# A change to a kernel

A Trainium2 kernel in Tile for eight cores. Each change is traced through the code before it is run; then its result is given, and at the end why.

## The inputs

From the reference program:

~~~python
kernel_name = 'mk_adaln_d1_jaxref_r4_da4f79'
~~~

The reference program's inputs, by name, type and shape, before any split over the cores:

~~~text
L0_attn_x: bfloat16 [4, 512, 512]
L0_attn_W_qkv: bfloat16 [1536, 512]
L0_attn_b_qkv: bfloat16 [1536]
L0_attn_W_out: bfloat16 [512, 512]
L0_attn_b_out: bfloat16 [512]
L0_ffn_Wg: bfloat16 [8, 512, 512]
L0_ffn_Wu: bfloat16 [8, 512, 512]
L0_ffn_Wd: bfloat16 [8, 512, 512]
L0_ffn_Ga: bfloat16 [2, 512, 64]
L0_ffn_Gb: bfloat16 [2, 64, 512]
L0_ffn_Ua: bfloat16 [2, 512, 64]
L0_ffn_Ub: bfloat16 [2, 64, 512]
L0_ffn_Da: bfloat16 [2, 512, 64]
L0_ffn_Db: bfloat16 [2, 64, 512]
L0_ffn_Wr: bfloat16 [512, 8]
L0_ffn_temperature: bfloat16 [1]
L0_c: bfloat16 [4, 512]
L0_wmod: bfloat16 [512, 3072]
~~~

## The kernel

This version passes the check below. Lines that stand in the diff are not repeated here, as marked.

~~~python
import math
import ml_dtypes
import numpy as np
from concourse import bass, mybir
from concourse.libnrt import get_dma_mask_from_physical, logical_to_physical_core_id, PhysicalAddress
F32 = mybir.dt.float32
BF = mybir.dt.bfloat16
F16 = mybir.dt.float16
ALU = mybir.AluOpType
ACT = mybir.ActivationFunctionType
AX = mybir.AxisListType
GROUPS = [list(range(8))]
def input_shard_spec():
    return {
        "L0_attn_x": (("core_a", "core_b"), None, None),
        "L0_c": (("core_a", "core_b"), None),
        "L0_attn_W_qkv": ("hbm", None),
        "L0_attn_b_qkv": ("hbm",),
    }
def _rank_pa(arm, r):
    base = arm.logical - arm.logical % 8
    phys = logical_to_physical_core_id(base + r, arm.node_id_4, trn_type="TRN2")
    return PhysicalAddress.from_phys(phys, node_id=arm.node_id_4)
def kernel(tc, ins, outs):
    nc = tc.nc
    out = outs[0]
    V, S, P, T = nc.vector, nc.scalar, nc.gpsimd, nc.tensor
    x = ins["L0_attn_x"]
    wq = ins["L0_attn_W_qkv"]
    bq = ins["L0_attn_b_qkv"]
    wo = ins["L0_attn_W_out"]
    bo = ins["L0_attn_b_out"]
    wmod = ins["L0_wmod"]
    cin = ins["L0_c"]
    pos = np.arange(512)[None, :]
    fr = 1.0 / 10000.0 ** (np.arange(0, 32, 2, dtype=np.float32) / 32)
    th = (fr.astype(np.float32)[:, None] * pos.astype(np.float32))
    cs, sn = np.cos(th), np.sin(th)
    cos32 = np.concatenate([cs, cs], 0)
    sin32 = np.concatenate([-sn, sn], 0)
    cosf = np.tile(cos32, (4, 1)).astype(np.float32)
    sinf = np.tile(sin32, (4, 1)).astype(np.float32)
    small = np.zeros((128, 16), np.float32)
    small[1, 0] = small[4, 0] = 1.0
    small[:, 1] = -0.5
    cf = np.concatenate([cosf, sinf, np.eye(128, dtype=np.float32), small], 1)
    cb = np.zeros((128, 128 * 5 + 16), np.float32)
    cb[:, 0:128] = np.eye(128)
    cb[:, 128:256] = np.where(np.arange(128)[None, :] > np.arange(128)[:, None], -30000.0, 0.0)
    cb[0::32, 256:384] = 1.0
# ... lines 51 to 61 stand in the diff
        wk_cm = tc.sbuf_pool(name="wk1", bufs=2)
# ... lines 63 to 83 stand in the diff
        nc.scalar.dma_start(out=tmpb[:], in_=ins["L0_ffn_temperature"].rearrange("(a n) -> a n", a=1).broadcast_to([128, 1]))
        wrt = per.tile([128, 4, 8], BF, name="wrt")
        nc.scalar.dma_start(out=wrt[:], in_=ins["L0_ffn_Wr"].rearrange("(k p) e -> p k e", p=128))
        pid = nc.sync.partition_id()
        xo = per.tile([128, 2, 512], BF, name="xo")
        nc.sync.dma_start(out=xo[:], in_=x[0, bass.ds((pid % 2) * 256, 256), :].rearrange("(i p) d -> p i d", p=128))
        ga_n = per.tile([128, 2, 4, 64], BF, name="ga_n")
        ua_n = per.tile([128, 2, 4, 64], BF, name="ua_n")
        da_n = per.tile([128, 2, 4, 64], BF, name="da_n")
        gb_t = per.tile([64, 2, 512], BF, name="gb_t")
        ub_t = per.tile([64, 2, 512], BF, name="ub_t")
        db_t = per.tile([64, 2, 512], BF, name="db_t")
        for t_, n_ in ((ga_n, "Ga"), (ua_n, "Ua"), (da_n, "Da")):
# ... lines 97 to 102 stand in the diff
                t_ = pool.tile([128, 4, 512], BF, name=f"{n_}{e}")
                eng.dma_start(out=t_[:], in_=ins["L0_ffn_" + n_][e].rearrange("(k p) f -> p k f", p=128))
                wts[n_, e] = t_[:]
        load_w(0, per, nc.sync)
        load_w(1, per, nc.sync)
        cosf_t, sinf_t = cft[:, 0:512], cft[:, 512:1024]
        idf, sml = cft[:, 1024:1152], cft[:, 1152:1168]
        idb, msk, sel = cbt[:, 0:128], cbt[:, 128:256], cbt[:, 256:384]
        selR, bsel = cbt[0:8, 384:512], cbt[0:1, 512:520]
        ones1 = per.tile([1, 128], BF, name="ones1")
# ... lines 113 to 120 stand in the diff
        gab = per.tile([128, 512], F32, name="gab")
        gbb = per.tile([128, 512], F32, name="gbb")
        ew = per.tile([128, 2, 8], F32, name="ew")
        if True:
            sg = at.tile([128, 4], F32, name="sg")
            S.activation(sg[:], ct[:], ACT.Tanh, scale=0.5)
            V.tensor_scalar(sg[:], sg[:], 0.5, 0.5, op0=ALU.mult, op1=ALU.add)
            sc = at.tile([128, 4], F32, name="sc")
            V.tensor_tensor(sc[:], sg[:], ct[:], op=ALU.mult)
            sc2 = at.tile([128, 4, 2], BF, name="sc2")
# ... lines 131 to 151 stand in the diff
            c8l = at1.tile([128, 4, 8], BF, name="c8l")
            V.memset(c8h[:], 0.0)
            V.memset(c8l[:], 0.0)
            for src, o in ((ca1[:], 0), (modc[:, 0, :], 3)):
                sb_ = src.unsqueeze(2).broadcast_to([128, 4, 3])
                V.tensor_copy(c8h[:, :, o:o + 3], sb_)
                V.tensor_tensor(c8l[:, :, o:o + 3], sb_, c8h[:, :, o:o + 3], op=ALU.subtract)
            st6 = at1.tile([128, 4, 6], F32, name="st6")
            mv = at.tile([128, 4, 2], F32, name="mv")
            for t in range(4):
                V.bn_stats(st6[:, t, :], xt[:, t, :])
                V.bn_aggr(mv[:, t, :], st6[:, t, :])
            ve = at.tile([128, 4], F32, name="ve")
            V.tensor_scalar(ve[:], mv[:, :, 1], 1e-5, None, op0=ALU.add)
            rst = at.tile([128, 4], F32, name="rst")
            P.tensor_tensor(rst[:], ve[:], sml[:, 1:2].broadcast_to([128, 4]), op=ALU.pow)
            std = at.tile([128, 4], F32, name="std")
            V.tensor_tensor(std[:], ve[:], rst[:], op=ALU.mult)
            ngm = at.tile([128, 4], F32, name="ngm")
            V.tensor_scalar(ngm[:], mv[:, :, 0], -1.0, None, op0=ALU.mult)
            f8 = at1.tile([128, 4, 8], BF, name="f8")
            for src, h0, h1, l0 in ((ngm, 0, 1, 2), (std, 3, 4, 5), (rst, 6, 6, 7)):
                V.tensor_copy(f8[:, :, h0], src[:])
                if h1 != h0:
                    V.tensor_copy(f8[:, :, h1], src[:])
                V.tensor_tensor(f8[:, :, l0], src[:], f8[:, :, h0], op=ALU.subtract)
            r8p = psT.tile([8, 512], BF, tag="t", name="r8p")
            for t in range(4):
                T.transpose(r8p[:, t * 128:(t + 1) * 128], f8[:, t, :], idb)
            rows8 = at1.tile([8, 512], BF, name="rows8")
            S.activation(rows8[:], r8p[:], ACT.Copy)
            rp = psA.tile([128, 512], F32, tag="a", name="rp")
            T.matmul(rp[:], selR, rows8[:], start=True, stop=True)
            cosR = at1.tile([128, 512], F32, name="cosR")
            sinR = at1.tile([128, 512], F32, name="sinR")
            V.tensor_tensor(cosR[:], rp[:], cosf_t, op=ALU.mult)
            V.tensor_tensor(sinR[:], rp[:], sinf_t, op=ALU.mult)
            xsh = [at1.tile([128, 512], BF, name=f"xsh{k}") for k in range(4)]
            xsl = [at1.tile([128, 512], BF, name=f"xsl{k}") for k in range(4)]
            for k in range(4):
                xp = psA.tile([128, 512], BF, tag="a", name="xp")
                for t in range(4):
                    T.transpose(xp[:, t * 128:(t + 1) * 128], xt[:, t, k * 128:(k + 1) * 128], idb)
                S.activation(xsh[k][:], xp[:], ACT.Copy, scale=ca1[:, k:k + 1])
                V.scalar_tensor_tensor(xsl[k][:], xp[:], ca1[:, k:k + 1], xsh[k][:], op0=ALU.mult, op1=ALU.subtract)
            wT = [at1.tile([128, 768], BF, name=f"wT{k}") for k in range(4)]
            for k in range(4):
                wp = psA.tile([128, 768], BF, tag="a", name="wp")
                for t in range(6):
                    T.transpose(wp[:, t * 128:(t + 1) * 128], wqn[:, t, k * 128:(k + 1) * 128], idb)
                S.activation(wT[k][:].rearrange("p (t h i) -> p t h i", t=3, h=8), wp[:].rearrange("p (h t i) -> p t h i", t=3, h=8), ACT.Copy)
            bqv = bqr[:].rearrange("p (h t i) -> p t h i", t=3, h=8)
            rowsC = at1.tile([8, 768], BF, name="rowsC")
            lv = sml[0:8, 0:1]
            lv2 = at.tile([8, 1], F32, name="lv2")
            V.tensor_scalar(lv2[:], lv, -2.0, 1.0, op0=ALU.mult, op1=ALU.add)
            for c0, c1 in ((0, 512), (512, 768)):
                up = psT.tile([8, 512], F32, tag="t", name="up")
                u_ = up[:, 0:c1 - c0]
                for k in range(4):
                    T.matmul(u_, c8h[:, k, :], wT[k][:, c0:c1], start=(k == 0), stop=False)
                    T.matmul(u_, c8l[:, k, :], wT[k][:, c0:c1], start=False, stop=False)
                T.matmul(u_, bsel, bqv[:, c0 // 256:c1 // 256], start=False, stop=True)
                uh = wk.tile([8, 512], BF, name="uh")
                S.activation(uh[:, 0:c1 - c0], u_, ACT.Copy)
                ut = wk.tile([8, 512], F32, name="ut")
                V.tensor_scalar(ut[:, 0:c1 - c0], uh[:, 0:c1 - c0], lv2[:], None, op0=ALU.mult)
# ... lines 219 to 226 stand in the diff
                for k in range(4):
                    T.matmul(pp[:], wT[k][:, hs], xsh[k][:], start=(k == 0), stop=False)
                    T.matmul(pp[:], wT[k][:, hs], xsl[k][:], start=False, stop=False)
                T.matmul(pp[:], rowsC[:, hs], rows8[:], start=False, stop=True)
                sh = wk.tile([128, 512], F32, tag="f2k", bufs=6, name="sh")
                V.stream_shuffle(sh[:], pp[:], swap)
                t1 = wk.tile([128, 512], F32, tag="f2k", bufs=6, name="t1")
                V.tensor_tensor(t1[:], pp[:], cosR[:], op=ALU.mult)
                t2 = wk.tile([128, 512], F32, tag="f2k", bufs=6, name="t2")
# ... lines 236 to 245 stand in the diff
                for k in range(4):
                    T.matmul(pp[:], xsh[k][:, ts], wT[k][:, 512:768], start=(k == 0), stop=False)
                    T.matmul(pp[:], xsl[k][:, ts], wT[k][:, 512:768], start=False, stop=False)
                T.matmul(pp[:], rows8[:, ts], rowsC[:, 512:768], start=False, stop=True)
# ... lines 250 to 340 stand in the diff
                V.tensor_scalar(sgn[:], modc[:, s_, :], 0.0, 2.0, op0=ALU.is_ge, op1=ALU.mult)
                V.tensor_scalar(sgn[:], sgn[:], -1.0, None, op0=ALU.add)
                ab = at.tile([128, 4], F32, name=f"ab{i_}")
                V.tensor_scalar(ab[:], modc[:, s_, :], -1.0, None, op0=ALU.mult)
                V.tensor_tensor(ab[:], ab[:], modc[:, s_, :], op=ALU.max)
                V.tensor_scalar(ab[:], ab[:], 0.25, None, op0=ALU.max)
                V.tensor_tensor(gcl[:, i_, :], ab[:], sgn[:], op=ALU.mult)
            onesf = at.tile([128, 128], F32, name="onesf")
            V.memset(onesf[:], 1.0)
            for i_, dst in ((0, gab), (1, gbb)):
                gp = psA.tile([128, 512], F32, tag="a", name="gp")
                for k in range(4):
                    dg = wk.tile([128, 128], F32, name="dg")
                    V.tensor_scalar(dg[:], idf, gcl[:, i_, k:k + 1], None, op0=ALU.mult)
                    T.matmul(gp[:, k * 128:(k + 1) * 128], onesf[:], dg[:], start=True, stop=True)
                S.activation(dst[:], gp[:], ACT.Copy)
            for k in range(4):
                wp = psA.tile([128, 512], BF, tag="a", name="wop")
# ... lines 359 to 374 stand in the diff
            cb1 = at.tile([128, 4], F32, name="cb1")
            V.tensor_scalar(cb1[:], modc[:, 4, :], 1.0, None, op0=ALU.add)
            for ib in range(2):
# ... lines 378 to 385 stand in the diff
                s6 = wk.tile([128, 6], F32, name="s6")
                V.bn_stats(s6[:], x1[:, ib, :])
                V.bn_aggr(mv2[:, ib, :], s6[:])
                V.tensor_scalar(ve2[:, ib:ib + 1], mv2[:, ib, 1:2], 1e-5, None, op0=ALU.add)
# ... lines 390 to 396 stand in the diff
                for k in range(4):
                    V.tensor_scalar(hf[:, k, :], tp[:, k * 128:(k + 1) * 128], cb1[:, k:k + 1], modc[:, 3, k:k + 1], op0=ALU.mult, op1=ALU.add)
                S.activation(h2h[:, :, isl], hf[:], ACT.Copy)
                V.tensor_tensor(h2l[:, :, isl], hf[:], h2h[:, :, isl], op=ALU.subtract)
            it = at.tile([128, 1], F32, name="it")
            V.tensor_copy(it[:], tmpb[:])
            V.reciprocal(it[:], it[:])
            lp = psT.tile([128, 2, 8], F32, tag="t", name="lp")
            for ib in range(2):
                isl = slice(ib * 128, ib * 128 + 128)
                for k in range(4):
                    T.matmul(lp[:, ib, :], h2h[:, k, isl], wrt[:, k, :], start=(k == 0), stop=False)
                    T.matmul(lp[:, ib, :], h2l[:, k, isl], wrt[:, k, :], start=False, stop=(k == 3))
            lg = at.tile([128, 2, 8], F32, name="lg")
            V.tensor_scalar(lg[:], lp[:], it[:], None, op0=ALU.mult)
            lo = 0.5 - math.log(4.0 / 3.0)
            llo = math.log(lo / (1.0 - lo))
            zn = at.tile([128, 2, 8], F32, name="zn")
            V.tensor_scalar(zn[:], lg[:], 0.0, None, op0=ALU.is_le)
            z2 = at.tile([128, 2, 8], F32, name="z2")
            V.tensor_scalar(z2[:], lg[:], llo, None, op0=ALU.is_ge)
            V.tensor_tensor(zn[:], zn[:], z2[:], op=ALU.mult)
            dd = at.tile([128, 2, 8], F32, name="dd")
            S.activation(dd[:], lg[:], ACT.Tanh, scale=0.5)
            V.tensor_scalar(dd[:], dd[:], 0.5, 0.5 - 1.0 / math.e, op0=ALU.mult, op1=ALU.add)
            S.activation(dd[:], dd[:], ACT.Abs)
            wz = at.tile([128, 2, 8], F32, name="wz")
            S.activation(wz[:], dd[:], ACT.Exp, scale=-10.0)
            V.tensor_tensor(wz[:], wz[:], zn[:], op=ALU.mult)
            fb = at.tile([128, 2, 8], F32, name="fb")
            S.activation(fb[:], dd[:], ACT.Exp, scale=-1.0 / 0.3)
            ws = at.tile([128, 2], F32, name="ws")
            V.reduce_sum(ws[:], wz[:], axis=AX.X)
            nz = at.tile([128, 2], F32, name="nz")
            V.tensor_scalar(nz[:], ws[:], 1e-8, None, op0=ALU.is_lt)
            fr_ = at.tile([128, 2, 8], F32, name="fr_")
            for ib in range(2):
                m8 = wk.tile([128, 8], F32, name="m8")
                V.max(m8[:], fb[:, ib, :])
                V.memset(m8[:, 2:8], -1.0)
                V.match_replace(fr_[:, ib, :], m8[:], fb[:, ib, :], 0.0)
            V.tensor_tensor(fb[:], fb[:], fr_[:], op=ALU.subtract)
            for ib in range(2):
                V.tensor_scalar(fb[:, ib, :], fb[:, ib, :], nz[:, ib:ib + 1], None, op0=ALU.mult)
                V.tensor_scalar(z2[:, ib, :], wz[:, ib, :], nz[:, ib:ib + 1], None, op0=ALU.mult)
            V.tensor_tensor(wz[:], wz[:], z2[:], op=ALU.subtract)
            V.tensor_tensor(wz[:], wz[:], fb[:], op=ALU.add)
            V.reduce_sum(ws[:], wz[:], axis=AX.X)
            V.tensor_scalar(ws[:], ws[:], 1e-8, None, op0=ALU.max)
            V.reciprocal(ws[:], ws[:])
            V.tensor_scalar(ws[:], ws[:], 0.5, None, op0=ALU.mult)
            for ib in range(2):
                V.tensor_scalar(ew[:, ib, :], wz[:, ib, :], ws[:, ib:ib + 1], None, op0=ALU.mult)
            for e in range(2):
                for an, bt, wt in ((ga_n, gb_t, "Wg"), (ua_n, ub_t, "Wu"), (da_n, db_t, "Wd")):
                    for k in range(4):
                        tp = psT.tile([64, 128], BF, tag="t", name="atp")
# ... lines 454 to 466 stand in the diff
                    for w_, p_ in ((wts["Wg", e], gp), (wts["Wu", e], up)):
                        for f in range(2):
# ... lines 469 to 504 stand in the diff
~~~

## The check

Each version is built for the chip and then run in the instruction-level simulator with its race detector on. The run must end, and the outputs must be finite and agree with the reference within bounds. A version can fail by a data race, a semaphore race, a deadlock, NaN or inf, wrong values, a read of memory that it has not written, or a refusal by the build. The simulator fills memory that was never written with NaN and refuses most reads of bytes that still belong to an earlier tile. Tile gives a tile its slot at its first write; tiles of one tag take their slots in the order in which the code first writes them, while other ready work may be reordered; a deadlock over slots is found when the kernel is built.

## Change 1, to the kernel above

~~~diff
--- before.py
+++ after.py
@@ -51,11 +51,14 @@
     cb[6:8, 384:512] = 1.0
     cb[0, 512 + 3:512 + 6] = 1.0
     cb[:, 528:656] = np.where(np.arange(128)[None, :] < np.arange(128)[:, None], -30000.0, 0.0)
+    dch = nc.inline_tensor(np.eye(128, dtype=np.float16), name="ch")
     dcf = nc.inline_tensor(cf, name="cf")
     dcb = nc.inline_tensor(cb.astype(ml_dtypes.bfloat16), name="cb")
-    with tc.sbuf_pool(name="per", bufs=1) as per, tc.psum_pool(name="psA", bufs=3) as psA, tc.psum_pool(name="psS", bufs=3) as psS, \
-            tc.psum_pool(name="psO", bufs=1) as psO, tc.psum_pool(name="psT", bufs=1) as psT:
-        wm = per.tile([128, 4, 6, 512], BF, name="wm")
+    with tc.sbuf_pool(name="per", bufs=1) as per, tc.psum_pool(name="psA", bufs=5) as psA, \
+            tc.psum_pool(name="psO", bufs=1) as psO, tc.psum_pool(name="psT", bufs=2) as psT, \
+            tc.sbuf_pool(name="at2", bufs=1) as at2:
+        wm25 = per.tile([128, 4, 4, 512], BF, name="wm25")
+        psS = psA
         at = per
         at1_cm = tc.sbuf_pool(name="at1", bufs=1)
         at1 = at1_cm.__enter__()
@@ -63,21 +66,25 @@
         wk = wk_cm.__enter__()
         xt = at1.tile([128, 4, 512], BF, name="xt")
         nc.sync.dma_start(out=xt[:], in_=x[0].rearrange("(t p) d -> p t d", p=128))
+        ct = per.tile([128, 4], BF, name="ct")
+        nc.scalar.dma_start(out=ct[:], in_=cin[0].rearrange("(k p) -> p k", p=128))
+        wm01 = at1.tile([128, 4, 2, 512], BF, name="wm01")
+        wmv = wmod.rearrange("(k p) (s c) -> p k s c", p=128, s=6)
+        nc.sync.dma_start(out=wm01[:], in_=wmv[:, :, 0:2, :])
         cbt = per.tile([128, 656], BF, name="cbt")
         nc.scalar.dma_start(out=cbt[:], in_=dcb[:, :])
-        ct = per.tile([128, 4], BF, name="ct")
-        nc.scalar.dma_start(out=ct[:], in_=cin[0].rearrange("(k p) -> p k", p=128))
-        wmv = wmod.rearrange("(k p) (s c) -> p k s c", p=128, s=6)
-        nc.sync.dma_start(out=wm[:, :, 0:2, :], in_=wmv[:, :, 0:2, :])
         wqn = at1.tile([128, 6, 512], BF, name="wqn")
         nc.scalar.dma_start(out=wqn[:], in_=wq.rearrange("(t p) d -> p t d", p=128))
         cft = per.tile([128, 1024 + 128 + 16], F32, name="cft")
         nc.sync.dma_start(out=cft[:], in_=dcf[:, :])
+        idht = per.tile([128, 128], F16, name="idht")
+        nc.scalar.dma_start(out=idht[:], in_=dch[:, :])
+        idh = idht[:]
         bqr = at1.tile([1, 768], BF, name="bqr")
         nc.scalar.dma_start(out=bqr[:], in_=bq.rearrange("(a n) -> a n", a=1))
         won = per.tile([128, 4, 512], BF, name="won")
         nc.sync.dma_start(out=won[:], in_=wo.rearrange("(t p) d -> p t d", p=128))
-        nc.sync.dma_start(out=wm[:, :, 2:6, :], in_=wmv[:, :, 2:6, :])
+        nc.sync.dma_start(out=wm25[:], in_=wmv[:, :, 2:6, :])
         bor = per.tile([1, 512], BF, name="bor")
         nc.scalar.dma_start(out=bor[:], in_=bo.rearrange("(a n) -> a n", a=1))
         tmpb = per.tile([128, 1], BF, name="tmpb")
@@ -97,6 +104,10 @@
             nc.sync.dma_start(out=t_[:], in_=ins["L0_ffn_" + n_].rearrange("e (k p) r -> p e k r", p=128))
         for t_, n_ in ((gb_t, "Gb"), (ub_t, "Ub"), (db_t, "Db")):
             nc.sync.dma_start(out=t_[:], in_=ins["L0_ffn_" + n_].rearrange("e r f -> r e f"))
+        big = nc.dram_tensor("big", [8, 256, 512], BF)
+        zt = per.tile([128, 512], BF, name="zt")
+        V.memset(zt[:], 0.0)
+        nc.sync.dma_start(out=big[:, :, :].rearrange("r (i p) d -> p (r i) d", p=128), in_=zt[:].unsqueeze(1).broadcast_to([128, 16, 512]))
         wts = {}
         def load_w(e, pool, eng):
             for n_ in ("Wg", "Wu", "Wd"):
@@ -113,8 +124,8 @@
         V.memset(ones1[:], 1.0)
         modc = per.tile([128, 6, 4], F32, name="modc")
         woT = [per.tile([128, 512], BF, name=f"woT{k}") for k in range(4)]
-        osend = [per.tile([128, 4, 128], F32, name=f"osend{g}") for g in range(2)]
-        orecv = [per.tile([128, 2, 256], F32, name=f"orecv{g}") for g in range(2)]
+        osend = [per.tile([128, 2, 2, 2, 128], BF, name=f"osend{g}") for g in range(2)]
+        orecv = [per.tile([128, 2, 512], BF, name=f"orecv{g}") for g in range(2)]
         x1 = per.tile([128, 2, 512], F32, name="x1")
         h2h = per.tile([128, 4, 256], BF, name="h2h")
         h2l = per.tile([128, 4, 256], BF, name="h2l")
@@ -131,21 +142,16 @@
             V.tensor_copy(sc2[:, :, 0], sc[:])
             V.tensor_tensor(sc2[:, :, 1], sc[:], sc2[:, :, 0], op=ALU.subtract)
             def mods(lo, hi):
+                wsrc, o_ = (wm01, 0) if lo == 0 else (wm25, 2)
                 mp = psT.tile([128, 6, 4, 2], F32, tag="t", name="mp")
                 for s_ in range(lo, hi):
                     for j in range(4):
                         for k in range(4):
-                            T.matmul(mp[:, s_, j, :], wm[:, k, s_, j * 128:(j + 1) * 128], sc2[:, k, :], start=(k == 0), stop=(k == 3))
+                            T.matmul(mp[:, s_, j, :], wsrc[:, k, s_ - o_, j * 128:(j + 1) * 128], sc2[:, k, :], start=(k == 0), stop=(k == 3))
                 mlo = at.tile([128, 6, 4], F32, name=f"mlo{lo}")
                 S.activation(mlo[:, lo:hi], mp[:, lo:hi, :, 1], ACT.Copy)
                 V.tensor_tensor(modc[:, lo:hi], mp[:, lo:hi, :, 0], mlo[:, lo:hi], op=ALU.add)
             mods(0, 2)
-            mods(2, 6)
-            wmw = wm[:].rearrange("p k s c -> p (k s c)").rearrange("p (e m k f) -> p e m k f", e=2, m=3, k=4)
-            for e in (6, 7):
-                for m_, n_ in enumerate(("Wg", "Wu", "Wd")):
-                    wts[n_, e] = wmw[:, e - 6, m_]
-                    nc.sync.dma_start(out=wts[n_, e], in_=ins["L0_ffn_" + n_][e].rearrange("(k p) f -> p k f", p=128))
             ca1 = at.tile([128, 4], F32, name="ca1")
             V.tensor_scalar(ca1[:], modc[:, 1, :], 1.0, None, op0=ALU.add)
             c8h = at1.tile([128, 4, 8], BF, name="c8h")
@@ -219,8 +225,7 @@
                 V.scalar_tensor_tensor(rowsC[:, c0:c1], u_, lv, ut[:, 0:c1 - c0], op0=ALU.mult, op1=ALU.add)
             swap = [(i + 16) % 32 for i in range(32)]
             qh, ql, kh, kl = {}, {}, {}, {}
-            vt = at1.tile([128, 4, 8, 65], F16, name="vt")
-            V.memset(vt[:, :, :, 64], 1.0)
+            vt = at2.tile([128, 4, 8, 64], F16, name="vt")
             def proj(g, t_, dh, dl):
                 pp = psA.tile([128, 512], F32, tag="a", name="pp")
                 hs = slice(t_ * 256 + g * 128, t_ * 256 + g * 128 + 128)
@@ -236,10 +241,10 @@
                 P.tensor_tensor(t2[:], sh[:], sinR[:], op=ALU.mult)
                 qr = wk.tile([128, 512], F32, tag="f2k", bufs=6, name="qr")
                 P.tensor_tensor(qr[:], t1[:], t2[:], op=ALU.add)
-                dh[g] = at1.tile([128, 512], BF, name=f"h{t_}{g}")
-                dl[g] = at1.tile([128, 512], BF, name=f"l{t_}{g}")
+                dh[g] = at2.tile([128, 512], BF, name=f"h{t_}{g}")
+                dl[g] = at2.tile([128, 512], BF, name=f"l{t_}{g}")
                 S.activation(dh[g][:], qr[:], ACT.Copy)
-                P.tensor_tensor(dl[g][:], qr[:], dh[g][:], op=ALU.subtract)
+                V.tensor_tensor(dl[g][:], qr[:], dh[g][:], op=ALU.subtract)
             def projv(t):
                 pp = psA.tile([128, 256], F32, tag="a", name="pv")
                 ts = slice(t * 128, (t + 1) * 128)
@@ -250,91 +255,103 @@
                 pv = pp[:].rearrange("p (h i) -> p h i", i=32)
                 S.activation(vt[:, t, :, 0:32], pv, ACT.Copy, scale=rst[:, t:t + 1])
                 V.scalar_tensor_tensor(vt[:, t, :, 32:64], pv, rst[:, t:t + 1], vt[:, t, :, 0:32], op0=ALU.mult, op1=ALU.subtract)
-            proj(0, 0, qh, ql)
-            proj(0, 1, kh, kl)
-            for t in range(4):
-                projv(t)
-            proj(1, 0, qh, ql)
-            proj(1, 1, kh, kl)
             isc = 1.0 / math.sqrt(32.0)
-            cm = tc.collective(replica_groups=GROUPS, shared_outs=[orecv[0][:], orecv[1][:]], sems=2)
-            cc = cm.__enter__()
-            for g in range(2):
-                nm = at1.tile([128, 4, 4, 32], BF, name=f"nm{g}")
-                P.memset(nm[:], 0.0)
-                mT = at1.tile([128, 512], BF, name=f"mT{g}")
-                for ib in range(4):
-                    n = (ib + 1) * 128
-                    isl = slice(ib * 128, n)
-                    mx = wk.tile([128, 4], F32, name="mx")
-                    for pr in range(2):
-                        sp = [psA.tile([128, 512], F32, tag="a", name="sp") for _ in range(2)]
-                        for q in range(2):
-                            T.matmul(sp[q][:, isl], idb, msk, start=True, stop=False, skip_group_check=True)
-                        for q in range(2):
-                            r = slice(32 * (2 * pr + q), 32 * (2 * pr + q) + 32)
-                            if ib:
-                                T.matmul(sp[q][:, 0:ib * 128], qh[g][r, isl], kh[g][r, 0:ib * 128], start=False, stop=False, skip_group_check=True)
-                            T.matmul(sp[q][:, isl], qh[g][r, isl], kh[g][r, isl], start=False, stop=True, skip_group_check=True)
-                        for q in range(2):
-                            hh = 2 * pr + q
-                            V.reduce_max(mx[:, hh:hh + 1], sp[q][:, 0:n], axis=AX.X)
-                    V.tensor_scalar(nm[:, ib, :, 0], mx[:], -1.0, None, op0=ALU.mult)
-                    tp = psT.tile([128, 128], BF, tag="t", name="tp")
-                    T.transpose(tp[:], nm[:, ib, :, :].rearrange("p a b -> p (a b)"), idb)
-                    V.tensor_copy(mT[:, isl], tp[:])
-                pts = {}
-                for pr in range(2):
-                    for jb in range(4):
-                        j0 = jb * 128
-                        sps = [psS.tile([128, 512], F32, tag="s", name="st") for _ in range(2)]
-                        ops = []
-                        for q in range(2):
-                            r = slice(32 * (2 * pr + q), 32 * (2 * pr + q) + 32)
-                            ops.append([(kh[g][r, j0:j0 + 128], qh[g][r, j0:512]), (kh[g][r, j0:j0 + 128], ql[g][r, j0:512]),
-                                        (kl[g][r, j0:j0 + 128], qh[g][r, j0:512]), (sel[r, :], mT[r, j0:512])])
-                        for q in range(2):
-                            T.matmul(sps[q][:, j0:j0 + 128], idb, cbt[:, 528:656], start=True, stop=False, skip_group_check=True)
-                        for m in range(4):
-                            for q in range(2):
-                                if jb < 3:
-                                    T.matmul(sps[q][:, j0 + 128:512], ops[q][m][0], ops[q][m][1][:, 128:], start=False, stop=(m == 3), skip_group_check=True)
-                                T.matmul(sps[q][:, j0:j0 + 128], ops[q][m][0], ops[q][m][1][:, 0:128], start=False, stop=(m == 3), skip_group_check=True)
-                        for q in range(2):
-                            hh = 2 * pr + q
-                            pt = wk.tile([128, 512], F16, tag=f"pt{jb}", bufs=4, name="pt")
-                            S.activation(pt[:, j0:512], sps[q][:, j0:512], ACT.Exp, scale=isc)
-                            pts[hh, jb] = pt
-                for ib in range(4):
-                    op = psO.tile([128, 4, 33], F32, tag="o", name="op")
-                    isl = slice(ib * 128, ib * 128 + 128)
-                    for hh in range(4):
-                        h = 4 * g + hh
-                        for jb in range(ib + 1):
-                            T.matmul(op[:, hh, 0:32], pts[hh, jb][:, isl], vt[:, jb, h, 0:32], start=(jb == 0), stop=False, skip_group_check=True)
-                            T.matmul(op[:, hh, 0:33], pts[hh, jb][:, isl], vt[:, jb, h, 32:65], start=False, stop=(jb == ib), skip_group_check=True)
-                    rc = wk.tile([128, 4], F32, name="rc")
-                    V.reciprocal(rc[:], op[:, :, 32])
-                    V.tensor_tensor(osend[g][:, ib, :].rearrange("p (h i) -> p h i", i=32), op[:, :, 0:32], rc[:].unsqueeze(2).broadcast_to([128, 4, 32]), op=ALU.mult)
+            def score(g, ib):
+                n = (ib + 1) * 128
+                isl = slice(ib * 128, n)
+                sp = [psA.tile([128, 512], F32, tag="a", name="sp") for _ in range(4)]
+                for q in range(4):
+                    T.matmul(sp[q][:, isl], idb, msk, start=True, stop=False, skip_group_check=True)
+                for m, (a_, b_) in enumerate(((qh, kh), (qh, kl), (ql, kh))):
+                    for q in range(4):
+                        r = slice(32 * q, 32 * q + 32)
+                        T.matmul(sp[q][:, 0:n], a_[g][r, isl], b_[g][r, 0:n], start=False, stop=(m == 2), skip_group_check=True)
+                mx = at2.tile([128, 4], F32, tag="mx", bufs=3, name="mx")
+                sm = at2.tile([128, 4], F32, tag="sm", bufs=3, name="sm")
+                pn = []
+                for q in range(4):
+                    V.reduce_max(mx[:, q:q + 1], sp[q][:, 0:n], axis=AX.X)
+                    V.tensor_scalar(mx[:, q:q + 1], mx[:, q:q + 1], -isc, None, op0=ALU.mult)
+                pf = []
+                for q in range(4):
+                    pf.append(at2.tile([128, 512], F32, tag="pf", bufs=8, name="pf"))
+                    S.activation(pf[q][:, 0:n], sp[q][:, 0:n], ACT.Exp, bias=mx[:, q:q + 1], scale=isc, accum_out=sm[:, q:q + 1])
+                V.reciprocal(sm[:], sm[:])
+                for q in range(4):
+                    p_ = at2.tile([128, 512], F16, tag="pn", bufs=8, name="pn")
+                    P.tensor_scalar(p_[:, 0:n], pf[q][:, 0:n], sm[:, q:q + 1], None, op0=ALU.mult)
+                    pn.append(p_)
+                return pn
+            def attend(g, ib, pn):
+                nb = ib + 1
+                hp = 8 // nb if nb < 3 else 2
+                hp = min(hp, 4)
+                op = psO.tile([128, 128], F32, tag="o", name="op")
+                pts = []
+                for q0 in range(0, 4, hp):
+                    tp = psT.tile([128, 1024], F16, tag="t", name="ptp")
+                    for q in range(q0, q0 + hp):
+                        for jb in range(nb):
+                            c_ = (q - q0) * nb + jb
+                            T.transpose(tp[:, c_ * 128:(c_ + 1) * 128], pn[q][:, jb * 128:(jb + 1) * 128], idh)
+                    pt = at2.tile([128, 1024], F16, tag="pt", bufs=3, name="pt")
+                    w_ = hp * nb * 128
+                    if (ib + q0 // 2) % 2:
+                        S.activation(pt[:, 0:w_], tp[:, 0:w_], ACT.Copy)
+                    else:
+                        V.tensor_copy(pt[:, 0:w_], tp[:, 0:w_])
+                    pts.append(pt)
+                for jb in range(nb):
+                    for hl in range(2):
+                        for q in range(4):
+                            c_ = (q % hp) * nb + jb
+                            T.matmul(op[32 * q:32 * q + 32, :], vt[:, jb, 4 * g + q, 32 * hl:32 * hl + 32], pts[q // hp][:, c_ * 128:(c_ + 1) * 128],
+                                     start=(jb == 0 and hl == 0), stop=(jb == nb - 1 and hl == 1), skip_group_check=True)
+                S.activation(osend[g][:, ib // 2, 0, ib % 2, :], op[:], ACT.Copy)
+                V.tensor_tensor(osend[g][:, ib // 2, 1, ib % 2, :], op[:], osend[g][:, ib // 2, 0, ib % 2, :], op=ALU.subtract)
+            def exchange(g):
                 for arm in tc.SwitchCoreId([mybir.EngineType.Pool], n=512):
                     par = arm.logical % 2
-                    tot = 0
                     for tgt in (0, 1):
                         pa = _rank_pa(arm, arm.logical % 8 - par + tgt)
                         mask = get_dma_mask_from_physical(arm.pa.phys, pa.phys)
-                        tot += 16
-                        cc.remote_dma(orecv[g][:, par, :], osend[g][:, 2 * tgt:2 * tgt + 2, :].rearrange("p a b -> p (a b)"),
+                        cc.remote_dma(orecv[g][:, par, :], osend[g][:, tgt].rearrange("p a b c -> p (a b c)"),
                                       remote_sem=cc.sems[g], pid=pa.pnc, routing_id=pa.rid, dma_engine_mask=mask)
+            proj(0, 0, qh, ql)
+            proj(0, 1, kh, kl)
+            order = [(g, ib) for g in range(2) for ib in (3, 2, 1, 0)]
+            cm = tc.collective(replica_groups=GROUPS, shared_outs=[orecv[0][:], orecv[1][:]], sems=2)
+            cc = cm.__enter__()
+            prev = None
+            for n_, (g, ib) in enumerate(order):
+                cur = (g, ib, score(g, ib))
+                if n_ == 0:
+                    for t in range(4):
+                        projv(t)
+                    proj(1, 0, qh, ql)
+                    proj(1, 1, kh, kl)
+                    wk_cm.__exit__(None, None, None)
+                    at1_cm.__exit__(None, None, None)
+                    late_cm = tc.sbuf_pool(name="late", bufs=1)
+                    late = late_cm.__enter__()
+                    wk_cm = tc.sbuf_pool(name="wk2", bufs=2)
+                    wk = wk_cm.__enter__()
+                    mods(2, 6)
+                if prev:
+                    attend(*prev)
+                    if prev[1] == 0:
+                        exchange(prev[0])
+                prev = cur
+            attend(*prev)
+            exchange(1)
+            for g in range(2):
                 cc.wait_inc(cc.sems[g], 32, acquire=[orecv[g][:]])
             cm.__exit__(None, None, None)
-            wk_cm.__exit__(None, None, None)
-            at1_cm.__exit__(None, None, None)
-            wk_cm = tc.sbuf_pool(name="wk2", bufs=2)
-            wk = wk_cm.__enter__()
-            late_cm = tc.sbuf_pool(name="late", bufs=1)
-            late = late_cm.__enter__()
-            for e in range(2, 6):
+            wts[("Wg", 6)], wts[("Wu", 6)], wts[("Wd", 6)] = (wm25[:].rearrange("p k s c -> p (k s c)")[:, 2048 * m_:2048 * m_ + 2048].rearrange("p (k f) -> p k f", k=4) for m_ in range(3))
+            for e in (2, 3, 4, 5, 7):
                 load_w(e, late, nc.sync)
+            for n_ in ("Wg", "Wu", "Wd"):
+                nc.sync.dma_start(out=wts[n_, 6], in_=ins["L0_ffn_" + n_][6].rearrange("(k p) f -> p k f", p=128))
             gcl = at.tile([128, 2, 4], F32, name="gcl")
             for i_, s_ in ((0, 2), (1, 5)):
                 sgn = at.tile([128, 4], F32, name=f"sgn{i_}")
@@ -359,16 +376,6 @@
                 for t in range(4):
                     T.transpose(wp[:, t * 128:(t + 1) * 128], won[:, t, k * 128:(k + 1) * 128], idb)
                 S.activation(woT[k][:], wp[:], ACT.Copy)
-            oth = [at.tile([128, 256], BF, name=f"oth{k}") for k in range(4)]
-            otl = [at.tile([128, 256], BF, name=f"otl{k}") for k in range(4)]
-            for g in range(2):
-                for s_ in range(2):
-                    k = 2 * s_ + g
-                    tp = psS.tile([128, 256], F32, tag="s", name="otp")
-                    for ib in range(2):
-                        T.transpose(tp[:, ib * 128:(ib + 1) * 128], orecv[g][:, s_, ib * 128:(ib + 1) * 128], idf)
-                    S.activation(oth[k][:], tp[:], ACT.Copy)
-                    V.tensor_tensor(otl[k][:], tp[:], oth[k][:], op=ALU.subtract)
             mv2 = at.tile([128, 2, 2], F32, name="mv2")
             ve2 = at.tile([128, 2], F32, name="ve2")
             rs2 = at.tile([128, 2], F32, name="rs2")
@@ -378,8 +385,8 @@
                 isl = slice(ib * 128, ib * 128 + 128)
                 pp = psA.tile([128, 512], F32, tag="a", name="po")
                 for k in range(4):
-                    T.matmul(pp[:], oth[k][:, isl], woT[k][:], start=(k == 0), stop=False)
-                    T.matmul(pp[:], otl[k][:, isl], woT[k][:], start=False, stop=False)
+                    T.matmul(pp[:], orecv[k % 2][:, k // 2, ib * 128:ib * 128 + 128], woT[k][:], start=(k == 0), stop=False)
+                    T.matmul(pp[:], orecv[k % 2][:, k // 2, 256 + ib * 128:256 + ib * 128 + 128], woT[k][:], start=False, stop=False)
                 T.matmul(pp[:], ones1[:], bor[:], start=False, stop=True)
                 V.tensor_tensor(x1[:, ib, :], pp[:], gab[:], op=ALU.mult)
                 V.tensor_tensor(x1[:, ib, :], x1[:, ib, :], xo[:, ib, :], op=ALU.add)
@@ -390,7 +397,7 @@
                 P.tensor_tensor(rs2[:, ib:ib + 1], ve2[:, ib:ib + 1], sml[:, 1:2], op=ALU.pow)
                 ln = wk.tile([128, 512], F32, name="ln")
                 V.tensor_scalar(ln[:], x1[:, ib, :], mv2[:, ib, 0:1], rs2[:, ib:ib + 1], op0=ALU.subtract, op1=ALU.mult)
-                tp = psS.tile([128, 512], F32, tag="s", name="ltp")
+                tp = psS.tile([128, 512], F32, tag="a", name="ltp")
                 for k in range(4):
                     T.transpose(tp[:, k * 128:(k + 1) * 128], ln[:, k * 128:(k + 1) * 128], idf)
                 hf = wk.tile([128, 4, 128], F32, name="hf")
@@ -454,13 +461,13 @@
                         T.transpose(tp[:], an[:, e, k, :], idb)
                         aT = wk.tile([64, 128], BF, name="aT")
                         V.tensor_copy(aT[:], tp[:])
-                        pp = psS.tile([128, 512], F32, tag="s", name="lr")
+                        pp = psS.tile([128, 512], F32, tag="a", name="lr")
                         T.matmul(pp[:], aT[:], bt[:, e, :], start=True, stop=True)
                         V.tensor_tensor(wts[wt, e][:, k, :], pp[:], wts[wt, e][:, k, :], op=ALU.add)
         acc = per.tile([128, 2, 512], F32, name="acc")
-        with tc.sbuf_pool(name="fw", bufs=2) as fw:
-            for e in (0, 6, 7, 1, 2, 3, 4, 5):
-                mid = fw.tile([128, 4, 256], BF, name="mid")
+        if True:
+            for e in (0, 1, 2, 3, 4, 5, 7, 6):
+                mid = at2.tile([128, 4, 256], BF, tag="pt", bufs=3, name="mid")
                 for f2 in range(2):
                     gp = psA.tile([128, 2, 256], F32, tag="a", name="g")
                     up = psA.tile([128, 2, 256], F32, tag="a", name="u")
@@ -469,36 +476,33 @@
                             ft = 2 * f2 + f
                             for k in range(4):
                                 T.matmul(p_[:, f, :], w_[:, k, ft * 128:(ft + 1) * 128], h2h[:, k, :], start=(k == 0), stop=(k == 3))
-                    th_ = fw.tile([128, 2, 256], F32, name="th_")
+                    th_ = at2.tile([128, 2, 256], F32, tag="pf", bufs=8, name="th_")
                     S.activation(th_[:], gp[:], ACT.Tanh, scale=0.5)
                     V.scalar_tensor_tensor(th_[:], th_[:], 1.0, gp[:], op0=ALU.add, op1=ALU.mult)
                     V.tensor_tensor(mid[:, 2 * f2:2 * f2 + 2, :], th_[:], up[:], op=ALU.mult)
                 for ib in range(2):
-                    dp = psS.tile([128, 512], F32, tag="s", name="d")
+                    dp = psS.tile([128, 512], F32, tag="a", name="d")
                     for k in range(4):
                         T.matmul(dp[:], mid[:, k, ib * 128:(ib + 1) * 128], wts["Wd", e][:, k, :], start=(k == 0), stop=(k == 3))
                     if e == 0:
                         V.tensor_scalar(acc[:, ib, :], dp[:], ew[:, ib, e:e + 1], None, op0=ALU.mult)
                     else:
                         V.scalar_tensor_tensor(acc[:, ib, :], dp[:], ew[:, ib, e:e + 1], acc[:, ib, :], op0=ALU.mult, op1=ALU.add)
-        big = late.tile([128, 8, 1024], BF, name="big")
-        P.memset(big[:], 0.0)
         y = per.tile([128, 1024], BF, name="y")
         for ib in range(2):
             V.tensor_tensor(acc[:, ib, :], acc[:, ib, :], gbb[:], op=ALU.mult)
             V.tensor_tensor(y[:, ib * 512:(ib + 1) * 512], acc[:, ib, :], x1[:, ib, :], op=ALU.add)
-        with tc.collective(replica_groups=GROUPS, shared_outs=[big[:]], sems=1, stream="out") as cc:
+        with tc.collective(replica_groups=GROUPS, shared_outs=[big[:, :, :]], sems=1, stream="out") as cc:
             for arm in tc.SwitchCoreId([mybir.EngineType.Pool], n=512):
                 r = arm.logical % 8
                 pa = _rank_pa(arm, 0)
                 mask = get_dma_mask_from_physical(arm.pa.phys, pa.phys)
-                cc.remote_dma(big[:, r, :], y[:], remote_sem=cc.sems[0], pid=pa.pnc, routing_id=pa.rid, dma_engine_mask=mask)
+                cc.remote_dma(big[r, :, :].rearrange("(i p) d -> p i d", p=128), y[:].rearrange("p (i d) -> p i d", i=2), remote_sem=cc.sems[0], pid=pa.pnc, routing_id=pa.rid, dma_engine_mask=mask)
                 if r == 0:
                     tot = 0
                     for s_ in range(8):
                         tot += bin(get_dma_mask_from_physical(_rank_pa(arm, s_).phys, pa.phys)).count("1")
-                    cc.wait_inc(cc.sems[0], tot, acquire=[big[:]])
-        ov = out.rearrange("b s d -> (b s) d").rearrange("(r i p) d -> p r i d", p=128, i=2)
-        nc.sync.dma_start(out=ov, in_=big[:].rearrange("p r (i d) -> p r i d", i=2))
+                    cc.wait_inc(cc.sems[0], tot, acquire=[big[:, :, :]])
+        nc.sync.dma_start(out=out.rearrange("b s d -> (b s d)").rearrange("(a n) -> a n", a=16), in_=big[:, :, :].rearrange("r t d -> (r t d)").rearrange("(a n) -> a n", a=16))
+        wk_cm.__exit__(None, None, None)
         late_cm.__exit__(None, None, None)
-        wk_cm.__exit__(None, None, None)
~~~

### Trace

1. Hunks in order.
 - Constants and pools: F16 identity `dch`; psA 5, psO 1, psT 2; new pool `at2`; `psS = psA`; `wm` becomes `wm25`.
 - Loads: `ct` earlier, `wm01` in at1, `idht` added.
 - DRAM `big` and its zeroing from `zt`.
 - `osend`/`orecv` become BF hi/lo pairs.
 - `mods` picks a source; `mods(2, 6)` and the e=6,7 loads move.
 - `vt` loses its ones column; q/k tiles go to at2; `dl` moves to Vector.
 - Attention becomes `score`, `attend`, `exchange`; the pool swap moves inside the first trip.
 - `late` loads 2,3,4,5,7; expert 6 goes into `wm25`.
 - `oth`/`otl` removed; `ltp`, `lr`, `d` use tag "a".
 - `mid`/`th_` borrow tags "pt"/"pf".
 - Output goes through DRAM `big`.

2. PSUM. 5+1+2 = 8 banks. Largest tiles: `ptp` [128,1024] F16 = 2048 B, `sp` 2048 B, `wp` 1536 B. Each fits one bank.

3. `mods`. lo=0 reads `wm01[:, k, s_ - 0]` for s=0,1; lo=2 reads `wm25` at 0..3 for s=2..5. Is a source dead by then? `mods(2, 6)` runs after at1 exits, but `wm25` and `sc2` are in per. `modc[:,0:2]` is written before `ca1` and `c8h` use it; indices 2 to 5 are first used by `sgn`, `cb1` and the `tensor_scalar` that writes `hf`, after the loop. Closed.

4. `score(0,3)`: n=512, isl=384:512. `T.matmul(sp[q][:, isl], idb, msk, start=True` clears the whole bank's bits and sets columns 384 to 511. Then `T.matmul(sp[q][:, 0:n]` with start=False covers clear and set columns together. Does it add onto old data in 0:384? The Trainium skill's PSUM page says the choice is made element by element, add where set and overwrite where clear, so 0:384 is overwritten and the mask stays in 384:512. The products for m=1,2 add everywhere. For ib=0 all columns are set. Four row tiles write four different `sp` tiles, hence four banks, so row-tile collisions do not arise.

5. Softmax. `mx` becomes -isc·max, and Exp computes exp(isc·s - isc·max) <= 1; masked entries are about -5300 before Exp, giving 0. `accum_out` fills each F32 column of `sm`, at least 1 because the row maximum contributes 1, so `V.reciprocal` is finite. Pool multiplies SBUF `pf` by `sm`, touching no PSUM. `p_` F16 columns 0:n are written, and `attend` transposes only jb < nb, the same columns.

6. `attend` by hand. nb=4: hp=2, two `ptp`, c_ up to 7, w_=1024. nb=3: hp=2, c_ up to 5, w_=768. nb=2: hp=4, c_ up to 7. nb=1: hp=min(8,4)=4, w_=512. `pts[q // hp]` and `(q % hp) * nb + jb` match the writes. Data, identity and transpose output are all F16.
 The matmul takes `vt` [128,32] stationary and gives O transposed at partitions 32q. Does each q's start erase its neighbours? The zero region is bank × written quadrant, and each q owns one quadrant, so four groups coexist. Different column tiles may share a bank.

7. `osend[g][:, ib // 2, 0/1, ib % 2, :]`: ib 0,1 go to target 0; ib 2,3 to target 1. Flattened, hi is 0:256 and lo is 256:512. The reader uses `orecv[k % 2][:, k // 2, ib * 128...]` and the same plus 256. Features: k=2·par+g matches heads 8·par+4g. As lhsT [features, tokens], it needs no transpose, so losing `oth`/`otl` leaves no missing name.

8. Slots. Trip order is score(n+1), attend(n). `pn` has 8 slots: score(n+2) needs slots of n, freed by attend(n), written earlier. `pf` 8 and `mx`/`sm` 3 are consumed inside score. `sp` takes 4 of 5; a slot reused from an earlier `sp` waits only for Exp. `pt` at most 2 of 3 live. In the expert loop `gp`, `up`, `dp` take 3 of 5; `mid` is 2048 B, equal to `pt`, and `th_` equals `pf`. No cycle appears.

9. Pools. at2 opens before at1; wk1 then at1 exit after the last proj; `late` then wk2 open and close in reverse at the end. What of at1 is used afterwards? q, k, `vt` are in at2, `rst` in per. Nothing found.

10. SBUF at the late phase, per partition. per: `wm25` 16384, `ct` 32, `cbt` 1312, `cft` 4672, `idht` 256, `won` 4096, `bor` 1024, `tmpb` 32, `wrt` 64, `xo` 2048 = 29920; adapters 9216, `zt` 1024, experts 0,1 24576 = 64736; `ones1`, `modc`, `woT`, `osend`, `orecv`, `x1`, `h2h`/`h2l`, `gab`/`gbb`, `ew` = 89728; `onesf` 512, `acc` 4096, `y` 2048, small tiles 1344 = 97728.
 at2: 4096+8192+192+16384+8192+6144 = 43200. `late`: 15×4096 = 61440. wk2: 2×(512+32+2048+2048+32+256) = 9856. Total 212224 against about 212,800: about 600 bytes spare. The earlier phase adds about 41 KB at1 and 18 KB wk1 to 141 KB, about 201 KB. It fits narrowly.

11. Exchange. Each g: both partners send 16 to `cc.sems[g]`, 32 in total, and `wait_inc(…32, acquire=…)` stands after both exchanges, one semaphore per g. `osend` is not rewritten. Closed.

12. Expert 6: its view is columns 0:6144 of 8192 in `wm25`. The loads overwrite bytes read by `mods(2, 6)`, written earlier in code on tracked tile bytes, so a WAR wait is placed.

13. `big`: zeroing covers 8×2 blocks of 128 rows, all 2048 rows. Core r writes `big[r]`, [128,2,512] on both sides. Could zeroing land after a remote write on core 0? `shared_outs=[big[:, :, :]]` names the tensor, so the entry must follow its earlier writer if DRAM accesses are tracked like the others; the printed lines show nothing against it. Core 0 acquires before the final read; other cores read their zeros. The last DMA is DRAM to DRAM, 16 rows of 65536 elements, with matching order (r i p). PSUM is not involved.

14. Weighing. No certain fault was found. The narrowest places are the roughly 600 spare bytes and the DRAM `big` ordering. The riskiest new access is the remote write into `big` over the zeroing, closed by `shared_outs=[big[:, :, :]]` and `acquire=[big[:, :, :]]`. The forecast is a pass.

Verdict before the run: it passes the check (chance of passing: 71 in 100).

### Result

The version passed the check.

## Why change 1 passed

A near version produced NaN or inf:

~~~text
concourse.bass_interp.WorkerFailure: Worker process crashed during simulation: 2 (exit code 1), 3 (exit code 1), 4 (exit code 1), 5 (exit code 1), 6 (exit code 1), 7 (exit code 1), 8 (exit code 1)
Worker 2 raised bass_rust.NonfiniteError: big has 1048576 nan elements, 100%
(The other workers' errors are in this exception's `raised`, and on stderr.)
~~~

From that version to this one:

~~~diff
--- before.py
+++ after.py
@@ -105,4 +105,8 @@
         for t_, n_ in ((gb_t, "Gb"), (ub_t, "Ub"), (db_t, "Db")):
             nc.sync.dma_start(out=t_[:], in_=ins["L0_ffn_" + n_].rearrange("e r f -> r e f"))
+        big = nc.dram_tensor("big", [8, 256, 512], BF)
+        zt = per.tile([128, 512], BF, name="zt")
+        V.memset(zt[:], 0.0)
+        nc.sync.dma_start(out=big[:, :, :].rearrange("r (i p) d -> p (r i) d", p=128), in_=zt[:].unsqueeze(1).broadcast_to([128, 16, 512]))
         wts = {}
         def load_w(e, pool, eng):
@@ -485,5 +489,4 @@
                     else:
                         V.scalar_tensor_tensor(acc[:, ib, :], dp[:], ew[:, ib, e:e + 1], acc[:, ib, :], op0=ALU.mult, op1=ALU.add)
-        big = nc.dram_tensor("big", [8, 256, 512], BF)
         y = per.tile([128, 1024], BF, name="y")
         for ib in range(2):
~~~

The place most easily broken is the DRAM scratch `big`. `_rank_pa(arm, 0)` sends every core's `y` to core 0, so the other seven cores receive nothing. Yet the closing `nc.sync.dma_start(out=out...` is outside the `if r == 0:` arm and reads all of `big` on every core.

Here `V.memset(zt[:], 0.0)` and the DMA from `zt[:].unsqueeze(1).broadcast_to([128, 16, 512])` write 16 × 128 = 2048 rows of 512 first. Seven cores then copy out finite zeros; core 0 copies the eight received slabs.

The near version lacks those lines and only declares `big` later. Its message reports "big has 1048576 nan elements, 100%". That is 8 × 256 × 512, the whole tensor. Seven workers crashed, which fits the seven non-receiving cores; worker 1 is likely core 0. The deciding rule is the check's NaN filling together with the code's unconditional read.

On core 0, zeros must not land over received data. `shared_outs=[big[:, :, :]]` names the tensor to the collective after the zeroing. The wait in `cc.wait_inc(cc.sems[0], tot, acquire=[big[:, :, :]])` is only declared, but core 0's later read of `big` waits for the count. The clean run agrees with both orders in the simulator.

On a chip. No chip run of this version is shown, and a pass in the simulator leaves that open.

The trace in hindsight. Step 13 decided it: zeroing covers all 2048 rows, and "other cores read their zeros". It did not spell out that these cores would read NaN without the fill; step 14 ranked core 0's ordering as the riskiest access instead.

Step 13's ordering rested on a conditional, "if DRAM accesses are tracked like the others"; the clean run found no race there. Step 10's sum recounts to 212224 bytes against about 212,800, leaving about 600. The accepted build settles only that the space fits, not that margin.

To carry over. When a shared output moves to a DRAM scratch that only one core receives but every core copies out, check that each core that receives nothing writes the whole scratch first, and that any fill on the receiver is ordered before the remote writes.
